# Rescheduling of projection epilogues, adjacency block production and late product sums in a two-layer graph megakernel

A Trainium2 kernel in Tile, reviewed for correctness before it was run.

## The reference

~~~python
import numpy as np
import jax
import jax.numpy as jnp
def _softmax(x, axis=-1):
    return jax.nn.softmax(x, axis=axis)
def _gelu(x):
    return jax.nn.gelu(x, approximate=True)
def _silu(x):
    return jax.nn.silu(x)
def _sigmoid(x):
    return jax.nn.sigmoid(x)
def _layernorm(x, axis=-1, eps=1e-5):
    m = jnp.mean(x, axis=axis, keepdims=True)
    v = jnp.var(x, axis=axis, keepdims=True)
    return (x - m) / jnp.sqrt(v + eps)
def _scatter_add(tgt, idx, src, axis=0):
    return tgt.at[idx].add(src)
def _segment_sum(src, seg, n):
    return jax.ops.segment_sum(src, seg, n)
kernel_name = 'mk_adj_resnorm_d2_adj_512_050c91'
def setup_inputs(seed: int = 0):
    np.random.seed(seed)
    _w = jnp.asarray
    def _rec_inputs():
        import jax
        import jax.numpy as jnp
        _gk = jax.random.key(seed)
        x = -0.0002928 + 1 * jax.random.normal(jax.random.fold_in(_gk, 1), (3327, 512), jnp.float32)
        _a = jax.random.bernoulli(jax.random.fold_in(_gk, 2), 0.00961827, (3327, 3327))
        _af = _a.astype(jnp.float32)
        adj = _af
        return x, adj
    x, adj = _rec_inputs()
    def _L0_gnn_setup():
        import jax, jax.numpy as jnp
        import numpy as np
        N = 8192
        D = 512
        L = 2
        NEG_SLOPE = 0.01
        def _gat_layer(x, W, adj):
            proj = x @ W
            Wh, Ws = jnp.split(proj, 2, axis=-1)
            scores = Wh @ Ws.T
            a = jax.nn.softmax(scores, axis=-1) * adj
            out = a @ Wh
            out = out + x
            return jax.nn.leaky_relu(out, NEG_SLOPE)
        key = jax.random.key(seed)
        k1, k2, k3 = jax.random.split(key, 3)
        inputs = jax.random.normal(k1, (N, D), dtype=jnp.float32)
        adj = jax.random.randint(k2, (N, N), 0, 2).astype(jnp.float32)
        W_stack = jax.random.normal(k3, (L, D, 2 * D), dtype=jnp.float32) * (1.0 / np.sqrt(D))
        return {'inputs': inputs, 'adj': adj, 'W_stack': W_stack}
    _L0_gnn_all = _L0_gnn_setup()
    _L0_gnn_in = {k: v for k, v in _L0_gnn_all.items() if k in ('W_stack', )}
    del _L0_gnn_all
    def _L1_gnn_setup():
        import jax, jax.numpy as jnp
        import numpy as np
        def _bin_sign(v):
            return jnp.sign(v)
        def _bin_sign_z(v):
            return jnp.maximum(jnp.sign(v), 0.0)
        key = jax.random.key(seed)
        k1, k2, k3 = jax.random.split(key, 3)
        N, D_IN, D_OUT = (8192, 512, 512)
        x = jax.random.normal(k1, (N, D_IN), dtype=jnp.float32)
        support = jax.random.uniform(k2, (N, N), dtype=jnp.float32)
        weight = jax.random.normal(k3, (D_OUT, D_IN), dtype=jnp.float32)
        return {'x': x, 'support': support, 'weight': weight}
    _L1_gnn_all = _L1_gnn_setup()
    _L1_gnn_in = {k: v for k, v in _L1_gnn_all.items() if k in ('weight', )}
    del _L1_gnn_all
    return {
        "x": x,
        "adj": adj,
        "L0_gnn_W_stack": _L0_gnn_in["W_stack"],
        "L1_gnn_weight": _L1_gnn_in["weight"],
    }
def reference(x, adj, L0_gnn_W_stack, L1_gnn_weight):
    import jax
    import jax.numpy as jnp
    def _L0_gnn_ref(inputs, adj, W_stack):
        import jax, jax.numpy as jnp
        import numpy as np
        N = 8192
        D = 512
        L = 2
        NEG_SLOPE = 0.01
        def _gat_layer(x, W, adj):
            proj = x @ W
            Wh, Ws = jnp.split(proj, 2, axis=-1)
            scores = Wh @ Ws.T
            a = jax.nn.softmax(scores, axis=-1) * adj
            out = a @ Wh
            out = out + x
            return jax.nn.leaky_relu(out, NEG_SLOPE)
        x = inputs
        for l in range(W_stack.shape[0]):
            x = _gat_layer(x, W_stack[l], adj)
        return x
    def _L1_gnn_ref(x, support, weight):
        import jax, jax.numpy as jnp
        import numpy as np
        def _bin_sign(v):
            return jnp.sign(v)
        def _bin_sign_z(v):
            return jnp.maximum(jnp.sign(v), 0.0)
        bw = _bin_sign(weight)
        ba = _bin_sign_z(x)
        xw = ba @ bw.T
        out = support @ xw
        return jax.nn.relu(out)
    x = _layernorm(x + _L0_gnn_ref(x, adj, L0_gnn_W_stack), axis=-1)
    x = _layernorm(x + _L1_gnn_ref(x, adj, L1_gnn_weight), axis=-1)
    return x
_drawn_inputs = setup_inputs
def setup_inputs(seed=0):
    import zlib
    import numpy as np
    out = dict(_drawn_inputs(seed))
    spreads = {}
    factors = {}
    for name, (base, spread) in spreads.items():
        noise = np.random.default_rng([zlib.crc32(name.encode()), seed]).standard_normal(out[name].shape)
        drawn = base * np.exp(spread * noise) if base else spread * noise
        out[name] = jnp.asarray(drawn.astype(out[name].dtype))
    for name, factor in factors.items():
        out[name] = (out[name] * factor).astype(out[name].dtype)
    return out
~~~

## The kernel before

This version passed the check below.

Parts that the change does not touch are left out, as marked.

~~~python
from contextlib import ExitStack
import concourse.bass as bass
import concourse.tile as tile
from concourse import mybir
from concourse.bass import ts
from concourse.masks import make_identity
from concourse._compat import with_exitstack
F32 = mybir.dt.float32
F16 = mybir.dt.float16
F8 = mybir.dt.float8e4
BF16 = mybir.dt.bfloat16
I32 = mybir.dt.int32
AF = mybir.ActivationFunctionType
ALU = mybir.AluOpType
AX = mybir.AxisListType
PSUM = bass.MemoryType.PSUM
P = 128
CT = 4
CW = CT * P
HW = CW // 2
NEG_SLOPE = 0.01
EPS = 1e-5
FAR = -1e30
# ... lines 24 to 32 left out
):
    nc = tc.nc
    N, D = x.shape
    L = w_stack.shape[0]
    KD = D // P
    HD = D // 2
    NT = -(-N // P)
    NC = -(-NT // CT)
    NQ = NT // 2
    assert NT % 2 == 0 and D == 4 * P
    def rows(t):
        return min(P, N - t * P)
    def tiles_of(c):
        return range(c * CT, min(NT, (c + 1) * CT))
    def halves_of(c):
# ... lines 48 to 52 left out
    keep = ctx.enter_context(tc.tile_pool(name="keep", bufs=1))
    ring = ctx.enter_context(tc.tile_pool(name="ring", bufs=2))
    ops = ctx.enter_context(tc.tile_pool(name="ops", bufs=2))
    small = ctx.enter_context(tc.tile_pool(name="small", bufs=4))
    ps_ch = ctx.enter_context(tc.tile_pool(name="ps_ch", bufs=3, space=PSUM))
    ps_acc = ctx.enter_context(tc.tile_pool(name="ps_acc", bufs=4, space=PSUM))
    ps_tr = ctx.enter_context(tc.tile_pool(name="ps_tr", bufs=1, space=PSUM))
    LOOK = 2 * NQ + 4
    SBUFS = LOOK + 3
    def slot(shape, dtype, name):
        return ring.tile(shape, dtype, tag="s", bufs=SBUFS, name=name)
    ident = keep.tile([P, P], F32, name="ident")
    make_identity(nc, ident)
    ident_h = keep.tile([P, P], BF16, name="ident_h")
    nc.vector.tensor_copy(ident_h, ident)
    ones = keep.tile([P, P], F32, name="ones")
    nc.vector.memset(ones, 1.0)
    eps = keep.tile([P, 1], F32, name="eps")
    nc.vector.memset(eps, EPS)
    mv = keep.tile([P, NT, 2], F32, name="mv")
    nc.vector.memset(mv, 1.0)
    rstd = keep.tile([P, NT], F32, name="rstd")
    cnt = keep.tile([P, NQ * NQ], F32, name="cnt")
    nc.vector.memset(cnt, 0.0)
    pad = P - rows(NT - 1)
    there = keep.tile([P, 2], F32, name="there")
    nc.vector.reduce_sum(there[:, 0:1], ident[:, : P - pad], axis=AX.X)
    nc.vector.tensor_scalar(there[:, 1:2], there[:, 0:1], -1.0, -FAR, ALU.add, ALU.mult)
    wh = [keep.tile([P, 3, HD], F32, name=f"wh{q}") for q in range(NQ)]
    x1_d = tc.dram_tile([N, D], F32, name="x1_d")
    h_d = tc.dram_tile([N, D], F32, name="h_d")
    xw_d = tc.dram_tile([NT, P, D], F16, name="xw_d")
    adj_d = tc.dram_tile([NQ, P, NQ, 7, P], F8, name="adj_d")
    xs_d = [tc.dram_tile([NQ, P, 8, 2, P], F32, name=f"xs_d{l}") for l in range(L)]
    ws_d = [tc.dram_tile([NQ, P, 4, HD], F32, name=f"ws_d{l}") for l in range(L)]
# ... lines 88 to 101 left out
    def seven(lane, name, multiply, c11, c12, c21, c22):
        pool, tag = lane
        bank, held = {}, {}
        def product(i, b, start):
            if start:
                bank[b] = pool.tile([P, HW], F32, tag=tag, name=f"p{b}_{name}")
            multiply(i, bank[b], start)
        def copied(i, b):
            if not held:
                two = slot([P, 2, HW], F32, f"h0_{name}"), slot([P, 2, HW], F32, f"h1_{name}")
                held.update(zip(("p1", "p5", "u2", "u3"), (t[:, e] for t in two for e in (0, 1))))
            nc.scalar.copy(held[i], bank[b])
        def add(to, a, b):
# ... lines 115 to 125 left out
    LEFT = dict(zip(range(1, 8), (A11, A12, S4, A22, S1, S2, S3)))
    RIGHT = dict(zip(range(1, 8), (B11, B21, B22, T4, T1, T2, T3)))
# ... lines 128 to 137 left out
    def weave(*lists):
        at = [
            ((i + 0.5) / len(part), n, do)
            for n, part in enumerate(lists) for i, do in enumerate(part)
        ]
        for _, _, do in sorted(at, key=lambda e: e[:2]):
            do()
    ch_lane, acc_lane, tr_lane = (ps_ch, "ch"), (ps_acc, "acc"), (ps_tr, "tr")
    w_rows, wT, m_of, wsum_of = {}, {}, {}, {}
    def load_w(l, h):
# ... lines 148 to 150 left out
    def transpose_w(l, h, k, lane):
        pool, tag = lane
        pt = pool.tile([P, D], F32, tag=tag, name=f"pwT_{l}_{h}_{k}")
# ... lines 154 to 157 left out
    def sums_w(l, k):
        if k == 0:
            wsum_of[l] = ops.tile([P, 4, 2, HD], F32, tag="gs", name=f"wsum_{l}")
# ... lines 161 to 165 left out
    def product_m(l, lane):
        pm = {}
        def one(d, k):
            if k == 0:
                pool, tag = lane
                pm[d] = pool.tile([P, D], F32, tag=tag, name=f"pm_{l}_{d}")
# ... lines 172 to 177 left out
    def project(l, pre):
        src = x if l == 0 else x1_d
        xTs, rows_of = {}, {}
        def load_x(c):
            rows_of[c] = []
            for t in tiles_of(c):
                xt = slot([P, D], F32, f"xr_{l}_{t}")
                load_rows(nc.sync, xt, src[t * P : t * P + rows(t), :], rows(t))
                rows_of[c].append(xt)
        def transpose_x(c, k, lane):
            if k == 0:
                xTs[c] = pre.tile([P, KD, CW], F32, tag="xT", bufs=2, name=f"xT_{l}_{c}")
            pool, tag = lane
            pt = pool.tile([P, CW], F32, tag=tag, name=f"pxt_{l}_{c}_{k}")
            w = 0
            for a, t in enumerate(tiles_of(c)):
                r = rows(t)
                nc.tensor.transpose(
# ... lines 196 to 200 left out
            else:
                copy_out(k, xTs[c][:, k, :w], pt[:, :w])
            n = len(tiles_of(c)) * P
            if w < n:
                nc.gpsimd.memset(xTs[c][:, k, w:n], 0.0)
        load_x(0)
        wa = pre.tile([P, KD, D], F32, tag="wa", bufs=1, name=f"wa_{l}")
# ... lines 208 to 214 left out
        for k in range(KD):
            transpose_x(0, k, acc_lane)
        if l == 0:
            for h in range(2):
                for k in range(KD):
                    transpose_w(l, h, k, (acc_lane, ch_lane)[h])
        if l == 0:
            for k in range(2):
# ... lines 223 to 225 left out
        wr = {B11: lo[:, :, :HD], B21: hi[:, :, :HD], B22: hi[:, :, HD:]}
        wr.update({i: wsum[:, e] for e, i in enumerate((T1, T2, T3, T4))})
        m = pre.tile([P, KD, D], F32, tag="m", bufs=1, name=f"m_{l}")
        if l == 0:
            m_of[l] = [m[:, 0:2], m[:, 2:4]]
        msum = pre.tile([P, 4, 2, HD], F32, tag="msum", bufs=1, name=f"msum_{l}")
        def left(lo, hi):
            of = {A11: lo[:, :, :HD], A12: hi[:, :, :HD], A21: lo[:, :, HD:], A22: hi[:, :, HD:]}
            of.update({i: msum[:, e] for e, i in enumerate((S1, S2, S3, S4))})
            return of
        ml = left(m[:, 0:2], m[:, 2:4])
        def keys(c, a):
# ... lines 238 to 241 left out
            s34 = slot([P, 2, 2, P], F32, f"s34_{l}_{q}")
            of = {
                A11: xT[:, 0:2, j1], A12: xT[:, 2:4, j1], A21: xT[:, 0:2, j2],
                A22: xT[:, 2:4, j2], S1: s12[:, 0], S2: s12[:, 1], S3: s34[:, 0],
                S4: s34[:, 1],
            }
            left_sums(*(of[i] for i in (A11, A12, A21, A22, S1, S2, S3, S4)))
            to = xs_d[l][q]
            for raw in (A11, A12, A21, A22):
                nc.gpsimd.dma_start(out=to[:, raw], in_=of[raw])
            nc.gpsimd.dma_start(out=to[:, S1 : S2 + 1], in_=s12)
            nc.gpsimd.dma_start(out=to[:, S3 : S4 + 1], in_=s34)
            return of
        def project_values(c, a, lane):
            q = c * CT // 2 + a
            of = {}
            b12 = slot([P, HD], F32, f"wb12_{l}_{q}")
            b11, b21, b22 = (wh[q][:, i] for i in range(3))
            def multiply(i, bank, start):
                for k in range(2):
                    nc.tensor.matmul(
                        bank, of[LEFT[i]][:, k], wr[RIGHT[i]][:, k],
                        start=(start and k == 0), stop=(k == 1), skip_group_check=True,
                    )
# ... lines 266 to 271 left out
            return (
                [lambda: of.update(keys(c, a))]
                + seven(lane, f"wh_{l}_{q}", multiply, b11, b12, b21, b22) + [done]
            )
        def queries(c, lanes):
            xT = xTs[c]
            gs = {
                i: slot([P, 2, HW], F32, f"gsp_{l}_{c}_{i}")
                for i in (range(7) if len(halves_of(c)) == 2 else (B11, B21))
            }
            def store(*which):
                for i in which:
                    nc.gpsimd.dma_start(out=gs_d[l][c][:, i], in_=gs[i])
            if len(halves_of(c)) == 1:
                def one(e):
                    pg = ps_ch.tile([P, HW], F32, tag="ch", name=f"pg_{l}_{c}_{e}")
# ... lines 288 to 300 left out
                xr[i] = slot([P, 2, HW], F32, f"xt_{l}_{c}_{i}")
            def sums():
                right_sums(xr[B11], lo[:, :, HW:], *(xr[i] for i in (B21, B22, T1, T2, T3, T4)))
            def multiply(et):
                def go(i, bank, start):
                    for k in range(2):
                        nc.tensor.matmul(
                            bank, ml[LEFT[i]][:, k, ts(et, P)], xr[RIGHT[i]][:, k],
                            start=(start and k == 0), stop=(k == 1), skip_group_check=True,
                        )
                return go
            def done():
                store(B11, B21, B22)
                right_sums(gs[B11], b12, *(gs[i] for i in (B21, B22, T1, T2, T3, T4)))
                store(T1, T2, T3, T4)
            one, two = (
                seven(lanes[et], f"g_{l}_{c}_{et}", multiply(et), gs[B11][:, et],
                      b12[:, et], gs[B21][:, et], gs[B22][:, et])
                for et in range(2)
            )
            return sums, one, two + [done]
        def sums_m():
            of = left(*m_of[l])
            left_sums(*(of[i] for i in (A11, A12, A21, A22, S1, S2, S3, S4)))
            if l > 0:
                for e in range(2):
                    nc.scalar.copy(m[:, 2 * e : 2 * e + 2], m_of[l][e])
        chains = {}
        def prepare(c):
            start, *chains[c] = queries(c, (ch_lane, ch_lane if c else acc_lane))
            if start:
                start()
        if l == 0:
            first, second = (project_values(0, a, ch_lane) for a in range(2))
            weave(product_m(l, acc_lane), first + second, [lambda: prepare(0)])
            sums_m()
        else:
            first, second = (
                project_values(0, a, lane) for a, lane in enumerate((ch_lane, acc_lane))
            )
            weave(first, second, [sums_m, lambda: prepare(0)])
        for c in range(NC):
            turns = []
            if c + 1 < NC:
                turns = [lambda k=k: transpose_x(c + 1, k, tr_lane) for k in range(KD)]
                turns.append(lambda: prepare(c + 1))
            if c + 2 < NC:
                load_x(c + 2)
            if c == 0:
                weave(*chains[c], turns)
            else:
                one, two = chains[c]
                pairs = []
                for a in range(len(tiles_of(c)) // 2):
                    pairs += project_values(c, a, acc_lane)
                weave(one + two, pairs, turns)
    bw = []
    def binary_weights():
        for k in range(KD):
            wt = ring.tile([P, D], F32, tag="h", name=f"wT_{k}")
            nc.sync.dma_start(out=wt, in_=weightT[ts(k, P), :])
            neg = ring.tile([P, D], BF16, tag="xr", name=f"neg_w_{k}")
            nc.vector.tensor_scalar(neg, wt, 0.0, None, ALU.is_lt)
            sg = keep.tile([P, D], BF16, name=f"bw_{k}")
            nc.vector.scalar_tensor_tensor(sg, wt, 0.0, neg, ALU.is_gt, ALU.subtract)
            bw.append(sg)
    def attention(l, att):
        last = l == L - 1
        steps = [(g, q) for g in range(NQ) for q in range(NQ)]
        ahead = [(c, q, s) for c in range(NC) for q in range(NQ) for s in range(2)]
        sc, top, total, off, adj, acc, gs, xs, ch = ({} for _ in range(9))
        asum, ws, out_ = {}, {}, {}
        WS = 3
        def load_gs(c, q):
            n = 7 if len(halves_of(c)) == 2 else B21 + 1
            gs[c] = ops.tile([P, 7, 2, HW], F32, tag="gs", bufs=2, name=f"gs_{l}_{c}")
            nc.sync.dma_start(out=gs[c][:, :n], in_=gs_d[l][c][:, :n])
        def load_xs(c, q):
            if len(halves_of(c)) == 2:
                groups = (S1, 4), (A22, 3)
            else:
                groups = (A11, 4),
            for i, (a, n) in enumerate(groups):
                t = ops.tile([P, 4 - i, 2, P], F32, tag=f"xs{i}", name=f"xs{i}_{l}_{c}_{q}")
# ... lines 385 to 387 left out
        def product(c, q, bank, a, b, start):
            if start:
                ch[bank] = ps_ch.tile([P, HW], F32, tag="ch", name=f"p{bank}_{l}_{c}_{q}")
# ... lines 391 to 395 left out
        def scores(c, q, s):
# ... lines 397 to 402 left out
            def copied(name, bank):
                ch[name] = att.tile([P, HW], F32, tag=name, bufs=1, name=f"{name}_{l}_{c}_{q}")
# ... lines 405 to 434 left out
            def maximum(i):
# ... lines 436 to 440 left out
                if q == 0:
                    top[i] = att.tile([P, 2, HW], F32, tag=f"top{i % 2}", bufs=1,
# ... lines 443 to 446 left out
            if s == 1:
                after.append((-0.05, lambda: maximum(mine[0])))
                if q == NQ - 1:
                    after.extend(column_max(c))
            if len(mine) == 1:
                return [(0.2, lambda: direct(s, 0)), (0.6, lambda: direct(s, 1))]
            if s == 0:
# ... lines 454 to 458 left out
        def column_max(c):
            n = len(tiles_of(c))
            mx = small.tile([P, CT], F32, tag="mx", name=f"mx_{l}_{c}")
            rep = [top[g][:, 1, ts(a, P)] for g in halves_of(c) for a in range(2)]
# ... lines 463 to 467 left out
            def across():
                pt = ps_tr.tile([P, CT, P], F32, tag="tr", name=f"ptop_{l}_{c}")
                for i, g in enumerate(halves_of(c)):
                    for a in range(2):
                        nc.tensor.transpose(
# ... lines 473 to 477 left out
            def back():
                pb = ps_tr.tile([P, CW], F32, tag="tr", name=f"poff_{l}_{c}")
                for a in range(n):
                    nc.tensor.transpose(pb[:, ts(a, P)], rep[a], ident)
                for i, g in enumerate(halves_of(c)):
                    off[g] = att.tile([P, 1, HW], F32, tag=f"off{i}", bufs=1,
# ... lines 484 to 486 left out
        def load_adj(g, q):
            i0, n = half_cols(g)
            at = att.tile([P, 2, HW], F32, tag="adj", bufs=4, name=f"adj_{l}_{g}_{q}")
            adj[g, q] = at
            if n < HW:
                nc.gpsimd.memset(at[:, :, n:], 0.0)
            if rows(2 * q + 1) < P:
                nc.gpsimd.memset(at[:, 1], 0.0)
            if rows(2 * q + 1) == P:
                nc.sync.dma_start(
                    out=at[:, :, :n],
                    in_=adjT[2 * q * P : (2 * q + 2) * P, i0 : i0 + n].rearrange(
                        "(a p) i -> p a i", p=P
                    ),
                )
                return
            for a in range(2):
                j = 2 * q + a
                load_rows(
                    nc.sync, at[:, a, :n],
                    adjT[j * P : j * P + rows(j), i0 : i0 + n], rows(j),
                )
        def shift(g, q):
            s = sc[g, q]
            nc.vector.tensor_tensor(s, s, off[g].to_broadcast([P, 2, HW]), ALU.subtract)
        def exponential(g, q):
            nc.scalar.activation(sc[g, q], sc[g, q], AF.Exp)
        def running(g, q):
            if q == 0:
                total[g] = att.tile([P, 2, HW], F32, tag="total", name=f"total_{l}_{g}")
                nc.vector.tensor_copy(total[g], sc[g, q])
            else:
                nc.vector.tensor_tensor(total[g], total[g], sc[g, q], ALU.add)
        def masked(g, q):
            s = sc[g, q]
            nc.vector.tensor_tensor(s, s, adj[g, q], ALU.mult)
            sums(g, q, s)
        def halved(g, q):
            at = adj[g, q]
            t = att.tile([P, 7, P], F8, tag="adj_b", bufs=2, name=f"ab_{g}_{q}")
            adj[g, q, "b"] = t
            nc.scalar.copy(t[:, 0:2], at[:, :, :P], saturate=False)
            nc.scalar.copy(t[:, 2], at[:, 1, P:], saturate=False)
        def halved_sums(g, q):
            at, t = adj[g, q], adj[g, q, "b"]
            a11, a21, a12, a22 = (at[:, k, ts(i, P)] for k in range(2) for i in range(2))
            s1, s2, s3, s4 = (t[:, i] for i in range(3, 7))
            for to, a, b, op in (
                (s1, a21, a22, ALU.add), (s2, s1, a11, ALU.subtract),
                (s3, a11, a21, ALU.subtract), (s4, a12, s2, ALU.subtract),
            ):
                nc.vector.tensor_tensor(to, a, b, op, saturate=False)
        def keep_blocks(g, q):
            nc.gpsimd.dma_start(out=adj_d[g][:, q], in_=adj.pop((g, q, "b")))
        def exact(g, q):
            at = adj.pop((g, q))
            i = g * NQ + q
            nc.vector.scalar_tensor_tensor(
                at, at, 0.0, at, ALU.is_gt, ALU.not_equal, accum_out=cnt[:, i : i + 1],
            )
        def sums(g, q, s):
            t = att.tile([P, 3, P], F32, tag="as", bufs=3, name=f"as_{l}_{g}_{q}")
            a11, a21, a12, a22 = s[:, 0, :P], s[:, 0, P:], s[:, 1, :P], s[:, 1, P:]
            s2, s3, s4 = (t[:, i] for i in range(3))
            nc.gpsimd.tensor_tensor(s3, a11, a21, ALU.subtract)
            nc.gpsimd.tensor_tensor(a21, a21, a22, ALU.add)
            nc.gpsimd.tensor_tensor(s2, a21, a11, ALU.subtract)
            nc.gpsimd.tensor_tensor(s4, a12, s2, ALU.subtract)
            asum[g, q] = a11, a12, s2, s3, a21, s4, a22
        def load_ws(g, q):
            t = att.tile([P, 4, HD], F32, tag="ws", bufs=WS, name=f"ws_{l}_{g}_{q}")
            nc.sync.dma_start(out=t, in_=ws_d[l][q])
            ws[g, q] = t
        def values(g, q):
            sc.pop((g, q))
            a = asum.pop((g, q))
            t = ws.pop((g, q))
            w = wh[q]
            b = w[:, 0], w[:, 1], t[:, 1], t[:, 2], t[:, 0], w[:, 2], t[:, 3]
            if q == 0:
                acc[g] = [
                    ps_acc.tile([P, 2, HD], F32, tag="acc", name=f"acc_{l}_{g}_{i}")
# ... lines 569 to 579 left out
        def take_out(g, i):
            def s(name):
                out_[name] = att.tile([P, HD], F32, tag=f"o{name}", bufs=1,
                                      name=f"o{name}_{l}_{g}")
                return out_[name]
            if i == 1:
                out_[g] = [
                    ring.tile([P, D], F32, tag="h", name=f"h_{l}_{t}") for t in half_tiles(g)
# ... lines 588 to 602 left out
        def finish(g):
            sm = total[g][:, 0]
            nc.gpsimd.tensor_tensor(sm, sm, total[g][:, 1], ALU.add)
            pz = ps_tr.tile([P, 2, P], F32, tag="tr", name=f"pz_{l}_{g}")
            rz = small.tile([P, 2], F32, tag="rz", name=f"rz_{l}_{g}")
            hs = out_.pop(g)
            mine = half_tiles(g)
            held = {}
# ... lines 611 to 615 left out
            def fetch(i):
                t = mine[i]
                span = slice(t * P, t * P + rows(t))
                for name, src in (("xres", x1_d), ("x0", x)) if last else (("xres", x),):
                    xr = ring.tile([P, D], F32, tag="xr", name=f"{name}_{l}_{t}")
# ... lines 621 to 635 left out
            def sign(i):
                t, hh = mine[i], hs[i]
                r = rows(t)
                st = small.tile([P, 6], F32, tag="bn", name=f"bn_{t}")
                nc.vector.bn_stats(st[:r], hh[:r])
                nc.vector.bn_aggr(mv[:r, t, :], st[:r])
                ba = held[i] = att.tile([P, D], BF16, tag="ba", bufs=1, name=f"ba_{t}")
                nc.vector.tensor_scalar(ba[:r], hh[:r], mv[:r, t, 0:1], None, ALU.is_gt)
            def turn(i):
                r = rows(mine[i])
                pt = ps_tr.tile([P, KD, P], BF16, tag="tr", name=f"pbt_{mine[i]}")
                for k in range(KD):
                    nc.tensor.transpose(pt[:, k, :r], held[i][:r, ts(k, P)], ident_h[:r, :r])
                held[i] = att.tile([P, KD, P], BF16, tag="baT", bufs=1, name=f"baT_{mine[i]}")
                nc.scalar.copy(held[i][:, :, :r], pt[:, :, :r])
            def linear(i):
                t = mine[i]
                r = rows(t)
                pw = ps_tr.tile([P, D], F32, tag="tr", name=f"pxw_{t}")
                for k in range(KD):
                    nc.tensor.matmul(
                        pw[:r], held[i][:, k, :r], bw[k], start=(k == 0), stop=(k == KD - 1)
                    )
                if g == NQ - 1:
                    nc.scalar.copy(xw[t][:r], pw[:r])
                    return
                xh = att.tile([P, D], F16, tag="ba", bufs=1, name=f"xwh_{t}")
                nc.scalar.copy(xh[:r], pw[:r])
                load_rows(nc.gpsimd, xw_d[t], xh, r)
            fetch(0)
            fetch(0)
            if not last:
                return [norm, lambda: residual(0), lambda: fetch(1), lambda: None,
                        lambda: residual(1)]
            return [
                norm, lambda: residual(0), lambda: (sign(0), fetch(1)), lambda: turn(0),
                lambda: linear(0), lambda: residual(1), lambda: sign(1), lambda: turn(1),
                lambda: linear(1),
            ]
        if last:
            binary_weights()
        else:
            end = len(ahead) - LOOK
            early = {}
            for h in range(2):
                early[end - 14 + 2 * h] = [(0.9, lambda h=h: load_w(l + 1, h))]
                for k in range(KD):
                    early[end - 6 + KD * h + k] = [
                        (0.75, lambda h=h, k=k: transpose_w(l + 1, h, k, tr_lane))
                    ]
            def begin_m():
                m_of[l + 1] = [
                    ops.tile([P, 2, D], F32, tag="xs0", name=f"m{e}_{l + 1}") for e in range(2)
                ]
            for k in range(2):
                early[end - 2 + k].append((0.8, lambda k=k: sums_w(l + 1, k)))
            n = len(steps) - end - 2
            early[end + 2] = [(0.2, begin_m)]
            for i, do in enumerate(product_m(l + 1, ch_lane)):
                early.setdefault(end + 2 + i * n // (KD * KD), []).append(
                    (0.3 + 0.4 * (i % 2), do)
                )
        first = NQ * (NQ - 4)
        mine = [i for i, e in enumerate(steps) if e[1] % L == l]
        room = [i for i, e in enumerate(steps[:first]) if e[1] % L != l][2:]
        late = [i for i in mine if i >= first]
        blocks = {i: steps[i] for i in mine if i < first}
        blocks.update(
            {room[n * len(room) // len(late)]: steps[i] for n, i in enumerate(late)}
        )
        later, after = [], []
        for v in range(-LOOK - 4, len(steps)):
            u = v + LOOK
            if 0 <= v + WS - 1 < len(steps):
                load_ws(*steps[v + WS - 1])
            if 0 <= v + 4 < len(steps):
                load_adj(*steps[v + 4])
                if blocks.get(v + 4, steps[v + 4]) != steps[v + 4]:
                    load_adj(*blocks[v + 4])
            for lead, load in ((2, load_xs), (4, load_gs)):
                if 0 <= u + lead < len(ahead):
                    c, q, h = ahead[u + lead]
                    if h == 0 and (lead == 2 or q == 0):
                        load(c, q)
            work, after = after, []
            if 0 <= v + 3 < len(steps):
                s3 = steps[v + 3]
                work += [(0.0, lambda: shift(*s3)), (0.12, lambda: exponential(*s3))]
            if 0 <= v + 2 < len(steps):
                s2 = steps[v + 2]
                work += [(0.01, lambda: running(*s2)), (0.4, lambda: masked(*s2))]
                of = blocks.get(v + 2)
                if of:
                    work += [
                        (-0.1, lambda: halved(*of)), (0.6, lambda: halved_sums(*of)),
                        (0.62, lambda: exact(*of)),
                    ]
                    after.append((0.05, lambda of=of: keep_blocks(*of)))
            if later:
                work += [(0.7, later.pop(0))]
            if 0 <= u < len(ahead):
                work += scores(*ahead[u])
            if v >= 0:
                work += values(*steps[v])
            if not last:
                work += early.get(v, [])
            for _, do in sorted(work, key=lambda e: e[0]):
                do()
            if v >= 0 and steps[v][1] == NQ - 1:
                later += finish(steps[v][0])
            if last:
                load_products(v)
        if not last:
            for do in later:
                do()
            return
        fill = [
            (g, b, p, i) for g in range(2) for b in range(3) for p in range(EARLY)
            for i in BANKS[b]
        ]
        for n, do in zip((4, 16, 48, 8, 12, 12, 12, 8, 8), later):
            do()
            for e in fill[:n]:
                aggregate(*e)
            fill = fill[n:]
        for e in fill:
            aggregate(*e)
        finale(att)
    JL = 2
    NS = -(-NQ // JL)
    EARLY = NQ - 2
    XH = NT // 2
    BANKS = (0, 1), (2, 3), (4, 5), (6,)
    BLOCKS = 0, 1, 4, 5, 3, 6, 2
    xw, xw_tiles, xt, ah, po = {}, [], {}, {}, {}
    def load_products(v):
        first = NQ * (NQ - 3), NQ * NQ - 16
        if v in first:
            xh = ops.tile([P, XH, D], F16, tag="gs", name=f"xw_{len(xw_tiles)}")
            xw_tiles.append(xh)
            for a in range(XH):
                xw[len(xw)] = xh[:, a]
        if v == first[1] and rows(NT - 1) < P:
            nc.gpsimd.memset(xw[NT - 1], 0.0)
        for t in range(2 * NQ - 2):
            g, i = divmod(t, 2)
            made = (g + 1) * NQ - 1 + (5, 9)[i]
            if v == max(made + 3, first[t // XH] + t % XH):
                nc.sync.dma_start(out=xw[t], in_=xw_d[t])
        p = v - NQ * (NQ - 1) - 2
        if 0 <= p < EARLY:
            product_sums(p)
        n = v - NQ * NQ + 3 * NS
        if 0 <= n < 3 * NS:
            load_aggregate(*divmod(n, NS))
    def product_sums(p):
        x1, x2 = xw[2 * p], xw[2 * p + 1]
        xt[p] = wh[p].bitcast(F16).rearrange("p a n -> p (a n)")[:, : 4 * HD].rearrange(
# ... lines 794 to 796 left out
    def load_aggregate(g, s):
        n = min(JL, NQ - s * JL)
        t = slot([P, JL, 7, P], F8, f"ahl_{g}_{s}")
        nc.sync.dma_start(out=t[:, :n], in_=adj_d[g][:, s * JL : s * JL + n])
        for p in range(n):
            ah[g, s * JL + p] = t[:, p]
    def aggregate(g, b, p, i):
        if p == 0 and i == BANKS[b][0]:
            pool, tag = (ps_acc, "acc") if g % 2 else (ps_ch, "ch") if b < 3 else (ps_tr, "tr")
            po[g, b] = pool.tile([P, 2, HD], F32, tag=tag, name=f"agg_{g}_{b}")
        x1, x2, t = xw[2 * p], xw[2 * p + 1], xt[p]
        of = x1[:, :HD], x2[:, :HD], t[:, 1], t[:, 2], t[:, 0], x2[:, HD:], t[:, 3]
        nc.tensor.matmul(
            po[g, b][:, i % 2], ah[g, p][:, BLOCKS[i]], of[i],
            start=(p == 0 and i % 2 == 0), stop=(p == NQ - 1), skip_group_check=True,
        )
    def finale(att):
        g0 = NQ - 1
        c_of, h_of, tmp, out_of = {}, {}, {}, {}
        nmean = small.tile([P, NT], F32, tag="nmean", bufs=1, name="nmean")
        bad = small.tile([P, 1], F32, tag="bad", name="bad")
        flag = small.tile([1, 1], F32, tag="flag", name="flag")
        flag_i = small.tile([1, 1], I32, tag="flag_i", name="flag_i")
# ... lines 820 to 823 left out
        def load_h(g):
            for t in half_tiles(g):
                h = h_of[t] = att.tile([P, D], F32, tag="adj", bufs=4, name=f"ho_{t}")
# ... lines 827 to 832 left out
        def take_out(g, b):
            def s(name):
                tmp[name] = att.tile([P, HD], F32, tag=f"o{name}", bufs=1, name=f"a{name}_{g}")
                return tmp[name]
            if b == 0:
                c_of[g] = [ring.tile([P, D], F32, tag="h", name=f"c_{t}") for t in half_tiles(g)]
# ... lines 839 to 851 left out
            else:
                nc.vector.tensor_tensor(hi[:, :HD], k[:, 0], tmp["u3"], ALU.add)
        def moments(t, c, tag=""):
            r = rows(t)
            h = h_of[t][:r]
            nc.vector.scalar_tensor_tensor(h, c[:r], 0.0, h, ALU.max, ALU.add)
            st = small.tile([P, 6], F32, tag="bn", name=f"bo{tag}_{t}")
            nc.vector.bn_stats(st[:r], h)
            m2 = small.tile([P, 2], F32, tag="mv2", name=f"mo{tag}_{t}")
            nc.vector.bn_aggr(m2[:r], st[:r])
            rs = small.tile([P, 1], F32, tag="rs", name=f"rs{tag}_{t}")
            nc.scalar.activation(rs[:r], m2[:r, 1:2], AF.Sqrt, bias=eps[:r])
            out_of[t] = m2, rs
        def scaled(t, eng):
            r = rows(t)
            h = h_of[t][:r]
            m2, rs = out_of[t]
            nc.vector.reciprocal(rs[:r], rs[:r])
            nc.vector.tensor_scalar(h, h, m2[:r, 0:1], rs[:r], ALU.subtract, ALU.mult)
            load_rows(eng, out[t * P : t * P + r, :], h, r)
        def check():
            nc.vector.reduce_max(bad, cnt, axis=AX.X)
            pb = ps_tr.tile([1, P], F32, tag="tr", name="pbad")
            nc.tensor.transpose(pb, bad, ident)
            nc.vector.reduce_max(flag, pb, axis=AX.X)
            nc.vector.tensor_copy(flag_i, flag)
        constants()
        for p in range(EARLY, NQ):
            product_sums(p)
        load_h(0)
        for g in range(NQ):
            todo = [
                (b, p, i) for b in range(4) for p in range(NQ) for i in BANKS[b]
                if g > 1 or b == 3 or p >= EARLY
            ]
            work = [
                ((n + 0.5) / len(todo), lambda e=e: aggregate(g, *e))
                for n, e in enumerate(todo)
            ]
            done = {b: (n + 1) / len(todo) for n, (b, p, i) in enumerate(todo)}
            t1, t2 = half_tiles(g)
            if g + 3 < NQ:
                work += [
                    (s / NS, lambda s=s: load_aggregate(g + 3, s)) for s in range(NS)
                ]
            if g + 1 < NQ:
                work.append((0.5, lambda: load_h(g + 1)))
            work += [(0.1, lambda: standard(t1)), (0.4, lambda: standard(t2))]
            if g == NQ - 2:
                work.append((0.95, check))
            if g < NQ - 1:
                for b in range(3):
                    work.append((done[b] + 0.02, lambda b=b: take_out(g, b)))
                work += [(0.98, lambda: moments(t1, c_of[g][0]))]
            if g > 0:
                u1, u2 = half_tiles(g - 1)
# ... lines 908 to 911 left out
                ]
            for _, do in sorted(work, key=lambda e: e[0]):
                do()
        inexact = nc.values_load(flag_i[0:1, 0:1], min_val=0, max_val=2 * CW)
        with tc.If(inexact < 1) as cmp:
# ... lines 917 to 924 left out
        with cmp.Else():
            for t in range(NT):
                r = rows(t)
                pf = ps_acc.tile([P, D], F32, tag="acc", name=f"aggf_{t}")
                for j in range(NT):
                    at = slot([P, P], F32, f"af_{t}_{j}")
                    load_rows(
                        nc.sync, at[:, :r],
                        adjT[j * P : j * P + rows(j), t * P : t * P + r], rows(j),
                    )
                    xf = slot([P, D], F32, f"xwf_{t}_{j}")
                    nc.vector.tensor_copy(xf[: rows(j)], xw[j][: rows(j)])
                    nc.tensor.matmul(
                        pf[:r], at[: rows(j), :r], xf[: rows(j)],
                        start=(j == 0), stop=(j == NT - 1),
                    )
                h = h_of[t] = att.tile([P, D], F32, tag="adj", bufs=4, name=f"hf_{t}")
# ... lines 942 to 945 left out
    for l in range(L):
        with tc.tile_pool(name=f"pre{l}", bufs=1, reuse_waits="tile") as pre:
            with tc.manual_schedule():
                project(l, pre)
        with tc.tile_pool(name=f"att{l}", bufs=2, reuse_waits="tile") as att:
            with tc.manual_schedule():
                attention(l, att)
_OUTS = [((3327, 512), "float32")]
def kernel(**inputs):
# ... lines 955 to 959 left out
    laid = {
        "x": inputs["x"],
        "adjT": _np.asarray(inputs["adj"]).T,
        "w_stack": inputs["L0_gnn_W_stack"],
        "weightT": _np.asarray(inputs["L1_gnn_weight"]).T,
# ... lines 965 to 967 left out
    for name, a in laid.items():
        a = _np.ascontiguousarray(a)
        arrays[f"in_{name}_dram"] = a
        args.append(nc.dram_tensor(f"in_{name}_dram", a.shape, _mybir.dt.from_np(a.dtype), kind="ExternalInput").ap())
    for i, (shape, dtype) in enumerate(_OUTS):
        dt = _mybir.dt.from_np(_np.dtype(dtype))
        args.append(nc.dram_tensor(f"out_{i}_dram", shape, dt, kind="ExternalOutput").ap())
# ... lines 975 to 979 left out
~~~

## The change

The change smooths engine load at the seams between chunks. In the projection, the closing steps of a chunk (stores and right-hand sums) are carried over into the next chunk's weave, and the next chunk's first key sums are made ahead of time. In the attention loop, the fp8 adjacency copies run after their sums and are stored later in the following trip. A repeated fetch is dropped, and one product sum moves from the finale into the tail of the last layer.

~~~diff
--- before.py
+++ after.py
@@ -324,13 +324,14 @@
             left_sums(*(of[i] for i in (A11, A12, A21, A22, S1, S2, S3, S4)))
             if l > 0:
                 for e in range(2):
                     nc.scalar.copy(m[:, 2 * e : 2 * e + 2], m_of[l][e])
-        chains = {}
+        chains, pairs_of, rest = {}, {}, []
         def prepare(c):
             start, *chains[c] = queries(c, (ch_lane, ch_lane if c else acc_lane))
             if start:
                 start()
+                rest.append(chains[c][1].pop())
         if l == 0:
             first, second = (project_values(0, a, ch_lane) for a in range(2))
             weave(product_m(l, acc_lane), first + second, [lambda: prepare(0)])
             sums_m()
@@ -342,19 +343,25 @@
         for c in range(NC):
             turns = []
             if c + 1 < NC:
                 turns = [lambda k=k: transpose_x(c + 1, k, tr_lane) for k in range(KD)]
-                turns.append(lambda: prepare(c + 1))
+                pairs_of[c + 1] = project_values(c + 1, 0, acc_lane)
+                turns += [pairs_of[c + 1].pop(0), lambda: prepare(c + 1)]
+            turns = rest + turns
+            rest = []
             if c + 2 < NC:
                 load_x(c + 2)
             if c == 0:
                 weave(*chains[c], turns)
             else:
                 one, two = chains[c]
-                pairs = []
-                for a in range(len(tiles_of(c)) // 2):
+                pairs = pairs_of[c]
+                for a in range(1, len(tiles_of(c)) // 2):
                     pairs += project_values(c, a, acc_lane)
+                rest.append(pairs.pop())
                 weave(one + two, pairs, turns)
+        for do in rest:
+            do()
     bw = []
     def binary_weights():
         for k in range(KD):
             wt = ring.tile([P, D], F32, tag="h", name=f"wT_{k}")
@@ -521,15 +528,16 @@
             s = sc[g, q]
             nc.vector.tensor_tensor(s, s, adj[g, q], ALU.mult)
             sums(g, q, s)
         def halved(g, q):
-            at = adj[g, q]
-            t = att.tile([P, 7, P], F8, tag="adj_b", bufs=2, name=f"ab_{g}_{q}")
-            adj[g, q, "b"] = t
+            at, t = adj[g, q], adj[g, q, "b"]
             nc.scalar.copy(t[:, 0:2], at[:, :, :P], saturate=False)
             nc.scalar.copy(t[:, 2], at[:, 1, P:], saturate=False)
         def halved_sums(g, q):
-            at, t = adj[g, q], adj[g, q, "b"]
+            at = adj[g, q]
+            t = adj[g, q, "b"] = att.tile(
+                [P, 7, P], F8, tag="adj_b", bufs=2, name=f"ab_{l}_{g}_{q}"
+            )
             a11, a21, a12, a22 = (at[:, k, ts(i, P)] for k in range(2) for i in range(2))
             s1, s2, s3, s4 = (t[:, i] for i in range(3, 7))
             for to, a, b, op in (
                 (s1, a21, a22, ALU.add), (s2, s1, a11, ALU.subtract),
@@ -662,9 +670,8 @@
                 xh = att.tile([P, D], F16, tag="ba", bufs=1, name=f"xwh_{t}")
                 nc.scalar.copy(xh[:r], pw[:r])
                 load_rows(nc.gpsimd, xw_d[t], xh, r)
             fetch(0)
-            fetch(0)
             if not last:
                 return [norm, lambda: residual(0), lambda: fetch(1), lambda: None,
                         lambda: residual(1)]
             return [
@@ -726,12 +733,12 @@
                 work += [(0.01, lambda: running(*s2)), (0.4, lambda: masked(*s2))]
                 of = blocks.get(v + 2)
                 if of:
                     work += [
-                        (-0.1, lambda: halved(*of)), (0.6, lambda: halved_sums(*of)),
-                        (0.62, lambda: exact(*of)),
+                        (0.6, lambda: halved_sums(*of)), (0.62, lambda: exact(*of)),
+                        (0.61, lambda: halved(*of)),
                     ]
-                    after.append((0.05, lambda of=of: keep_blocks(*of)))
+                    after.append((0.5, lambda of=of: keep_blocks(*of)))
             if later:
                 work += [(0.7, later.pop(0))]
             if 0 <= u < len(ahead):
                 work += scores(*ahead[u])
@@ -752,10 +759,12 @@
         fill = [
             (g, b, p, i) for g in range(2) for b in range(3) for p in range(EARLY)
             for i in BANKS[b]
         ]
-        for n, do in zip((4, 16, 48, 8, 12, 12, 12, 8, 8), later):
+        for e, (n, do) in enumerate(zip((4, 16, 48, 8, 12, 12, 12, 8, 8), later)):
             do()
+            if e == 6:
+                product_sums(EARLY)
             for e in fill[:n]:
                 aggregate(*e)
             fill = fill[n:]
         for e in fill:
@@ -875,10 +884,9 @@
             nc.tensor.transpose(pb, bad, ident)
             nc.vector.reduce_max(flag, pb, axis=AX.X)
             nc.vector.tensor_copy(flag_i, flag)
         constants()
-        for p in range(EARLY, NQ):
-            product_sums(p)
+        product_sums(NQ - 1)
         load_h(0)
         for g in range(NQ):
             todo = [
                 (b, p, i) for b in range(4) for p in range(NQ) for i in BANKS[b]
~~~

## The check

The check is the build for the chip, then a run in the instruction-level simulator with its race detector on. The run must end, and the outputs must be finite and agree with the reference within bounds. The ways it can end:

A. it passes
B. a data race: two accesses to the same memory (SBUF, PSUM or DRAM) that nothing orders, a PSUM bank conflict among them
C. a semaphore race: a wait that different increments can meet, or an increment or clear that is not ordered with a wait and can change what the wait sees
D. deadlock or hang: instructions wait on each other for ever, whether the build finds the cycle, the simulator stops, or the run times out
E. NaN or inf turns up in an output or on the way
F. wrong values: finite, but they differ from the reference by more than the check allows
G. a read of memory that was never written or still holds another tile's data, or an access out of bounds
H. the build refuses the kernel: no space, an operand or instruction that the hardware rules do not allow, or a check of the builder such as low-precision accumulation
I. the chip stops the program with an error

## The review, before the run

**Attention: adjacency blocks.** `halved_sums` (0.6) now creates `adj[g, q, "b"]`. `halved` (0.61) reads that entry, and `exact` (0.62) pops and overwrites `at`. The sort keeps this order, and Tile tracks the ACT read against the in-place write. `keep_blocks` runs at 0.5 of the next trip, before that trip's 0.6 allocation, so two `adj_b` slots suffice. The last block trip is no later than v = len(steps) - 3, so its `after` entry still runs. Safe.

**Fetch.** `fetch(0)` was issued twice with the same sources. One issue still supplies the residual tiles. Safe.

**Product sums.** NQ = 13 and EARLY = 11. `product_sums(EARLY)` needs `xw[22]` and `xw[23]`, which are loaded at v = 163 and 167. It overwrites `wh[11]`, last read by `values` inside the loop, which ends at v = 168. The early `fill` entries use only p < 11. `product_sums(NQ - 1)` needs `xw[24]` and `xw[25]`, written by the two `linear` steps before the finale. The loop variable `e` is reused by `for e in fill[:n]`, but only after the `e == 6` test. Safe.

**Projection: values.** `pairs_of[c + 1].pop(0)` is the `keys` lambda, placed after the four `transpose_x` turns that fill `xTs[c + 1]`. `rest.append(pairs.pop())` removes the pair's final `done` during trip c. It runs in trip c+1, or in the final `for do in rest`. Its inputs are complete by then. Safe in order.

**Projection: queries. This deserves the least trust.** `queries` returns `sums, one, two + [done]`. In `prepare(c)`, `rest.append(chains[c][1].pop())` therefore takes `done` of chunk c at preparation time, before any step of that chunk's chains has run.

- `prepare(0)` runs before the loop, so `rest` is `[done_0]`. Trip 0 executes `turns = rest + turns` and then `weave(*chains[c], turns)`.
- `turns` then holds seven entries: `done_0`, four transposes, the keys and `prepare(1)`. `done_0` sits at 0.5/7 = 0.07, while `one` and `two` spread over 0 to 1.
- Later trips repeat this. `prepare(c + 1)` runs inside trip c's weave, after `rest = []`. `prepare` sees the rebound closure variable, so `done_{c+1}` lands in the list that trip c+1 takes.
- In trip c+1, `rest` is the previous pair's `done` (from trip 2 on) followed by `done_{c+1}`. From trip 2 on the latter runs at about 1.5/8 = 0.19 of the very weave holding `one + two`.
- For c >= 1, `two` starts only at the middle of that weave, so the `[:, 1]` half of every result cannot exist by then.

`done` first issues `store(B11, B21, B22)`, a DMA out of `gs[B11]`, `gs[B21]` and `gs[B22]`. It then runs `right_sums(gs[B11], b12, ...)`. These are fresh `slot` tiles whose only visible producers are the two `seven` chains. Seven products per chain cannot have finished at 0.07.

The schedule is manual, so each engine issues its instructions in program order. Tile orders the later writes behind the early read as a WAR. That removes a race but cannot supply the data.

The tile therefore has no written content when it is read. If its slot comes from the 33-slot `s` ring, the bytes are unwritten or belong to an earlier row, weight or sum tile. The simulator refuses the latter. Unwritten bytes are NaN. Nothing stores the correct B11, B21 and B22 afterwards, because `done` runs once. Chunk 6 has a single half and appears to escape through `if start:`.

**Slots.** The early `done` makes T1 to T4 occupy slots sooner. A rough live count (x rows 8, `xr` 4, `gs` 7, `b12` 1, held 4, pair tiles about 5) gives about 29 of 33. That is tight, and a build-time cycle is possible but less likely. A builder complaint about a tile read before its first write is also possible.

**PSUM.** The lanes and bank tags are unchanged. No new accumulation group shares a bank.

Chances: A 0.03, B 0.03, C 0.01, D 0.10, E 0.09, F 0.06, G 0.56, H 0.11, I 0.01.

Forecast: G

## The result

The version read memory that it had not written, or went out of bounds.

~~~text
RuntimeError: Attempt to read data for sbuf tensor gsp_0_0_0_307 (id: 60) accessed memory that's potentially conflicting with
  - s12_0_1_323 (line 63, id: 72)
~~~

## The repair

A later version passed the same check. Against the failing version:

~~~diff
--- before.py
+++ after.py
@@ -324,36 +324,35 @@
             left_sums(*(of[i] for i in (A11, A12, A21, A22, S1, S2, S3, S4)))
             if l > 0:
                 for e in range(2):
                     nc.scalar.copy(m[:, 2 * e : 2 * e + 2], m_of[l][e])
         chains, pairs_of, rest = {}, {}, []
         def prepare(c):
             start, *chains[c] = queries(c, (ch_lane, ch_lane if c else acc_lane))
             if start:
                 start()
-                rest.append(chains[c][1].pop())
         if l == 0:
             first, second = (project_values(0, a, ch_lane) for a in range(2))
             weave(product_m(l, acc_lane), first + second, [lambda: prepare(0)])
             sums_m()
         else:
             first, second = (
                 project_values(0, a, lane) for a, lane in enumerate((ch_lane, acc_lane))
             )
             weave(first, second, [sums_m, lambda: prepare(0)])
         for c in range(NC):
             turns = []
             if c + 1 < NC:
                 turns = [lambda k=k: transpose_x(c + 1, k, tr_lane) for k in range(KD)]
                 pairs_of[c + 1] = project_values(c + 1, 0, acc_lane)
                 turns += [pairs_of[c + 1].pop(0), lambda: prepare(c + 1)]
             turns = rest + turns
-            rest = []
+            rest = [chains[c][1].pop()] if chains[c][1] else []
             if c + 2 < NC:
                 load_x(c + 2)
             if c == 0:
                 weave(*chains[c], turns)
             else:
                 one, two = chains[c]
                 pairs = pairs_of[c]
                 for a in range(1, len(tiles_of(c)) // 2):
                     pairs += project_values(c, a, acc_lane)
~~~

## Which parts matter

Each of these was run through the same check:

- only the part of the repair at lines 333 to 333 (from `rest.append(chains[c][1].pop())`) of the failing version: passed the check
- only the part of the repair at lines 350 to 350 (from `rest = []`) of the failing version: read memory that it had not written, or went out of bounds, as before

## Why

The fault is when one list is popped. `queries` returns `sums, one, two + [done]`, so the last entry of the second chain is `done`. It stores `gs[B11]`, `gs[B21]` and `gs[B22]`, and then builds T1 to T4 from them and `b12`. The change added `rest.append(chains[c][1].pop())` to `prepare`, which takes `done` out of the chain before any step of that chunk's chains has run.

For chunk 0 in layer 0 the order is as follows.

- `prepare(0)` runs in the weave before the loop, at fraction 0.5. It makes the `gsp` tile objects and leaves `rest` holding `done_0`.
- The steps of pair q = 1 begin in that weave just after the half. Its `keys` writes `s12_0_1`, also a tile of ring tag "s".
- In trip 0, `turns = rest + turns` puts `done_0` first of seven entries, at 0.5/7 = 0.07. The chains that fill `gs` are spread over 0 to 1 of the same weave.
- `done_0` first calls `store(B11, B21, B22)`, whose first DMA reads `gs[B11]`.

The message names that read. `gsp_0_0_0_307` is layer 0, chunk 0, index 0, and B11 is 0 as far as the visible uses show. The bytes read conflict with `s12_0_1_323`, and line 63 is the `ring.tile` call in `slot`. The writers of this tile had not filled it, so at least some of the bytes read still counted as the other tile's.

Trip 1 would repeat the fault. Trip 0 defers no pair's `done`, so `rest` would hold `done_1` alone, again at 0.5/7 = 0.07 of the weave that computes its inputs. In trips 2 to 5 it would hold the pair's `done` and then the chunk's `done`, at 1.5/8 = 0.19. No run got that far.

The runs of parts settle what cures it.

- Removing line 333 alone passed. `done` then stays last in `two`. For c = 0 it sorts at 1 - 0.5/(m+1), behind the last step of `one` at 1 - 0.5/m, and for later chunks it ends `one + two`. Every producer is issued before it. This corrects the order and does not merely silence the check.
- Changing line 350 alone failed as before. `prepare` still takes `done` early, and the pop at line 350 then removes another step from the chain.

Line 350 in the full repair keeps the deferral and makes it sound. In trip c, `rest = [chains[c][1].pop()] if chains[c][1] else []` takes `done` out after `turns = rest + turns`, so `done` of chunk c runs in trip c+1, once the chains of trip c are complete. It is a scheduling choice and not part of the cure.

The repair leaves the changes to `halved`, `keep_blocks`, `fetch` and `product_sums` as they were, and that version passed. They have nothing to do with the fault. The same holds for deferring the pair's `done` through `rest.append(pairs.pop())`.

The evidence does not settle whether some part of `gsp_0_0_0` had been written by 0.07, because the body of `seven` is partly left out. It also does not show whether `s12_0_1` still had readers at that moment.

## On a chip

It would do harm if such a program were run: the DMAs in `done` would copy whatever bytes lie at those addresses into `gs_d`, T1 to T4 would be summed from the same bytes and `b12`, and nothing stores the right values later, so the attention scores would be wrong. This rests on the code, where `done` is issued once per chunk and ahead of the last of its producers; it was not run on a chip.

## The review in hindsight

The review named both the cause and the letter. The deciding step was to ask when the pop happens rather than what it removes: it "takes `done` of chunk c at preparation time, before any step of that chunk's chains has run". It then worked out the position, 0.5/7 = 0.07, against chains spread over 0 to 1. It also followed the rebinding of `rest` through the closure into later trips.

It was right too that a WAR edge "removes a race but cannot supply the data", which kept it from choosing B, and that a tile from the "s" ring could show an earlier tile's bytes. The message did name such a tile, `s12_0_1_323`.

One sentence goes further than its argument. "The tile therefore has no written content when it is read" was drawn from the point that seven products cannot have finished, which shows only that the tile is incomplete. The steps of `seven` that would settle it are partly left out.

## What to carry to other kernels

When a closing step is moved out of a list of closures into a carried-over list, check at which moment it is popped as well as in which trip it runs. Here a pop at preparation put the consumer in the same weave as its producers, while a pop in the trip that runs the chain put it one trip later. Compute the sort fractions of the consumer and of the last producer, since a tracker that follows issue order will order a read placed too early but cannot give it the data.
